# Prologue rescheduling: full-width K/V projection of the first own half, and a uniform ACT/DVE split of the transpose evacuations across the steps

A Trainium2 kernel in raw Bass for eight cores, reviewed for correctness before it was run.

## The reference

~~~python
import numpy as np
import jax
import jax.numpy as jnp
def _softmax(x, axis=-1):
    return jax.nn.softmax(x, axis=axis)
def _gelu(x):
    return jax.nn.gelu(x, approximate=True)
def _silu(x):
    return jax.nn.silu(x)
def _sigmoid(x):
    return jax.nn.sigmoid(x)
def _layernorm(x, axis=-1, eps=1e-5):
    m = jnp.mean(x, axis=axis, keepdims=True)
    v = jnp.var(x, axis=axis, keepdims=True)
    return (x - m) / jnp.sqrt(v + eps)
def _scatter_add(tgt, idx, src, axis=0):
    return tgt.at[idx].add(src)
def _segment_sum(src, seg, n):
    return jax.ops.segment_sum(src, seg, n)
kernel_name = 'mk_prb_d1_jaxref_4096_2d658f'
def setup_inputs(seed: int = 0):
    np.random.seed(seed)
    _w = jnp.asarray
    def _L0_attn_setup():
        import jax, jax.numpy as jnp
        import numpy as np
        H = 32
        DH = 128
        WINDOW = 512
        SCALE = 1.0 / float(np.sqrt(DH))
        ROPE_BASE = 10000.0
        def _rope_cache(S, D, base=ROPE_BASE):
            inv_freq = 1.0 / base ** (np.arange(0, D, 2, dtype=np.float32) / D)
            t = np.arange(S, dtype=np.float32)
            f = np.outer(t, inv_freq)
            cos = np.zeros((S, D), dtype=np.float32)
            sin = np.zeros((S, D), dtype=np.float32)
            cos[:, 0::2] = np.cos(f)
            cos[:, 1::2] = np.cos(f)
            sin[:, 0::2] = np.sin(f)
            sin[:, 1::2] = np.sin(f)
            return (jnp.asarray(cos), jnp.asarray(sin))
        def _rotate_half(x):
            h = x.shape[-1] // 2
            return jnp.concatenate([-x[..., h:], x[..., :h]], axis=-1)
        def _sliding_window_attn(Q, K, V, scale, window):
            B, Hh, S, D = Q.shape
            out = jnp.zeros_like(Q)
            half = window // 2
            for i in range(0, S, half):
                end = min(i + window, S)
                Qw = Q[:, :, i:end]
                Kw = K[:, i:end]
                Vw = V[:, i:end]
                scores = jnp.einsum('bhqd,bkd->bhqk', Qw, Kw) * scale
                attn = jax.nn.sigmoid(scores)
                attn = attn / jnp.sum(attn, axis=-1, keepdims=True)
                wout = jnp.einsum('bhqk,bkd->bhqd', attn, Vw)
                if i == 0:
                    out = out.at[:, :, i:end].set(wout)
                else:
                    oe = min(i + half, S)
                    alpha = jnp.linspace(0.0, 1.0, oe - i, dtype=Q.dtype).reshape(1, 1, -1, 1)
                    blended = (1.0 - alpha) * out[:, :, i:oe] + alpha * wout[:, :, :oe - i]
                    out = out.at[:, :, i:oe].set(blended)
                    if oe < end:
                        out = out.at[:, :, oe:end].set(wout[:, :, oe - i:])
            return out
        key = jax.random.key(seed)
        k0, k1, k2, k3, k4 = jax.random.split(key, 5)
        B, S, HD = (8, 1024, 4096)
        x = jax.random.normal(k0, (B, S, HD), dtype=jnp.float32)
        Wq = jax.random.normal(k1, (HD, HD), dtype=jnp.float32) * 0.02
        Wk = jax.random.normal(k2, (DH, HD), dtype=jnp.float32) * 0.02
        Wv = jax.random.normal(k3, (DH, HD), dtype=jnp.float32) * 0.02
        Wo = jax.random.normal(k4, (HD, HD), dtype=jnp.float32) * 0.02
        return {'x': x, 'Wq': Wq, 'Wk': Wk, 'Wv': Wv, 'Wo': Wo}
    _L0_attn_in = _L0_attn_setup()
    def _L0_ffn_setup():
        import jax, jax.numpy as jnp
        import numpy as np
        WBITS = 4
        ZERO = 2.0 ** (WBITS - 1)
        def _dequant(q, s):
            g = q.shape[0] // s.shape[0]
            scale_full = jnp.repeat(s, g, axis=0)
            return (q.astype(s.dtype) - ZERO) * scale_full
        key = jax.random.key(seed)
        ks = jax.random.split(key, 7)
        H, I = (4096, 11008)
        G = 128
        x = jax.random.normal(ks[0], (4, 2048, H), dtype=jnp.float32)
        gate_q = jax.random.randint(ks[1], (H, I), 0, 2 ** WBITS, dtype=jnp.int32)
        up_q = jax.random.randint(ks[2], (H, I), 0, 2 ** WBITS, dtype=jnp.int32)
        down_q = jax.random.randint(ks[3], (I, H), 0, 2 ** WBITS, dtype=jnp.int32)
        gate_s = jax.random.uniform(ks[4], (H // G, I), dtype=jnp.float32) * 0.01
        up_s = jax.random.uniform(ks[5], (H // G, I), dtype=jnp.float32) * 0.01
        down_s = jax.random.uniform(ks[6], (I // G, H), dtype=jnp.float32) * 0.01
        return {'x': x, 'gate_q': gate_q, 'gate_s': gate_s, 'up_q': up_q, 'up_s': up_s, 'down_q': down_q, 'down_s': down_s}
    _L0_ffn_in = _L0_ffn_setup()
    _d = {
        "L0_attn_x": _L0_attn_in["x"],
        "L0_attn_Wq": _L0_attn_in["Wq"],
        "L0_attn_Wk": _L0_attn_in["Wk"],
        "L0_attn_Wv": _L0_attn_in["Wv"],
        "L0_attn_Wo": _L0_attn_in["Wo"],
        "L0_ffn_gate_q": _L0_ffn_in["gate_q"],
        "L0_ffn_gate_s": _L0_ffn_in["gate_s"],
        "L0_ffn_up_q": _L0_ffn_in["up_q"],
        "L0_ffn_up_s": _L0_ffn_in["up_s"],
        "L0_ffn_down_q": _L0_ffn_in["down_q"],
        "L0_ffn_down_s": _L0_ffn_in["down_s"],
    }
    _x0 = _d["L0_attn_x"]
    _d["L0_attn_x"] = jax.random.normal(jax.random.fold_in(jax.random.key(seed), 1), (1, 8192, 4096), dtype=_x0.dtype)
    del _x0
    return _d
def reference(L0_attn_x, L0_attn_Wq, L0_attn_Wk, L0_attn_Wv, L0_attn_Wo, L0_ffn_gate_q, L0_ffn_gate_s, L0_ffn_up_q, L0_ffn_up_s, L0_ffn_down_q, L0_ffn_down_s):
    def _L0_attn_ref(x, Wq, Wk, Wv, Wo):
        import jax, jax.numpy as jnp
        import numpy as np
        H = 32
        DH = 128
        WINDOW = 512
        SCALE = 1.0 / float(np.sqrt(DH))
        ROPE_BASE = 10000.0
        def _rope_cache(S, D, base=ROPE_BASE):
            inv_freq = 1.0 / base ** (np.arange(0, D, 2, dtype=np.float32) / D)
            t = np.arange(S, dtype=np.float32)
            f = np.outer(t, inv_freq)
            cos = np.zeros((S, D), dtype=np.float32)
            sin = np.zeros((S, D), dtype=np.float32)
            cos[:, 0::2] = np.cos(f)
            cos[:, 1::2] = np.cos(f)
            sin[:, 0::2] = np.sin(f)
            sin[:, 1::2] = np.sin(f)
            return (jnp.asarray(cos), jnp.asarray(sin))
        def _rotate_half(x):
            h = x.shape[-1] // 2
            return jnp.concatenate([-x[..., h:], x[..., :h]], axis=-1)
        def _sliding_window_attn(Q, K, V, scale, window):
            B, Hh, S, D = Q.shape
            out = jnp.zeros_like(Q)
            half = window // 2
            for i in range(0, S, half):
                end = min(i + window, S)
                Qw = Q[:, :, i:end]
                Kw = K[:, i:end]
                Vw = V[:, i:end]
                scores = jnp.einsum('bhqd,bkd->bhqk', Qw, Kw) * scale
                attn = jax.nn.sigmoid(scores)
                attn = attn / jnp.sum(attn, axis=-1, keepdims=True)
                wout = jnp.einsum('bhqk,bkd->bhqd', attn, Vw)
                if i == 0:
                    out = out.at[:, :, i:end].set(wout)
                else:
                    oe = min(i + half, S)
                    alpha = jnp.linspace(0.0, 1.0, oe - i, dtype=Q.dtype).reshape(1, 1, -1, 1)
                    blended = (1.0 - alpha) * out[:, :, i:oe] + alpha * wout[:, :, :oe - i]
                    out = out.at[:, :, i:oe].set(blended)
                    if oe < end:
                        out = out.at[:, :, oe:end].set(wout[:, :, oe - i:])
            return out
        B, S, HD = x.shape
        Q = (x @ Wq.T).reshape(B, S, H, DH).transpose(0, 2, 1, 3)
        K = x @ Wk.T
        V = x @ Wv.T
        cos, sin = _rope_cache(S, DH)
        Qr = Q * cos + _rotate_half(Q) * sin
        Kr = K * cos + _rotate_half(K) * sin
        out = _sliding_window_attn(Qr, Kr, V, SCALE, WINDOW)
        out = out.transpose(0, 2, 1, 3).reshape(B, S, HD)
        return out @ Wo.T
    def _L0_ffn_ref(x, gate_q, gate_s, up_q, up_s, down_q, down_s):
        import jax, jax.numpy as jnp
        import numpy as np
        WBITS = 4
        ZERO = 2.0 ** (WBITS - 1)
        def _dequant(q, s):
            g = q.shape[0] // s.shape[0]
            scale_full = jnp.repeat(s, g, axis=0)
            return (q.astype(s.dtype) - ZERO) * scale_full
        Wg = _dequant(gate_q, gate_s)
        Wu = _dequant(up_q, up_s)
        Wd = _dequant(down_q, down_s)
        g = jnp.einsum('bsh,hi->bsi', x, Wg)
        u = jnp.einsum('bsh,hi->bsi', x, Wu)
        return jnp.einsum('bsi,ih->bsh', jax.nn.silu(g) * u, Wd)
    x = L0_attn_x
    xn = _layernorm(x, axis=-1)
    x = x + _L0_attn_ref(xn, L0_attn_Wq, L0_attn_Wk, L0_attn_Wv, L0_attn_Wo) + _L0_ffn_ref(xn, L0_ffn_gate_q, L0_ffn_gate_s, L0_ffn_up_q, L0_ffn_up_s, L0_ffn_down_q, L0_ffn_down_s)
    return x
~~~

## The kernel before

This version passed the check below.

Parts that the change does not touch are left out, as marked.

~~~python
import contextlib
import math
import numpy as np
import ml_dtypes
import concourse.bass as bass
import concourse.mybir as mybir
from concourse.bass_utils import run_bass_kernel_spmd
F32 = mybir.dt.float32
BF16 = mybir.dt.bfloat16
I32 = mybir.dt.int32
I16 = mybir.dt.int16
AF = mybir.ActivationFunctionType
ALU = mybir.AluOpType
NCORE = 8
S = 8192
D = 4096
NH = 32
DH = 128
NJ = 32
TOWN = 1024
THALO = 1536
NIC = 86
NHS = 8
NTC = 8
SCALE = 1.0 / math.sqrt(DH)
EPS = 1e-5
BF16NP = ml_dtypes.bfloat16
ENGS = ("sync", "gpsimd", "tensor", "vector", "scalar")
NYA = 32
NYB = 32
NYC = NIC - NYA - NYB
_kept = iter(range(NYA + NYB))
_streamed = iter(range(NYA + NYB, NIC))
ORD = [next(_streamed) if n % 4 == 3 or n == NIC - 1 else next(_kept)
       for n in range(NIC)]
FEAT = (32 * np.arange(128)[None, :] + np.arange(NJ)[:, None]).reshape(-1)
SEG = [0] * 42 + [1] * 42 + [2] * 2
# ... lines 38 to 51 left out
QBLK = [(0, 1), (0, 2), (0, 3), (1, 4), (2, 4), (3, 4)]
SGROUPS = [
# ... lines 54 to 58 left out
VW = 130
class Sem:
    def __init__(self, stack, nc, name):
        self.h = stack.enter_context(nc.semaphore(name))
        self.v = 0
class Prog:
    def __init__(self):
        self.items = {e: [] for e in ENGS}
        self.passed = {e: {} for e in ENGS}
    def op(self, eng, emit, waits=(), sem=None, n=1):
        need = []
        for s, v in waits:
            if v > self.passed[eng].get(s, 0):
                self.passed[eng][s] = v
                need.append((s.h, v))
        tok = None
        if sem is not None:
            sem.v += n
            tok = (sem, sem.v)
        self.items[eng].append((need, emit, sem, n))
        return tok
    def run(self, nc):
        def replay(obj, recs):
            for need, emit, sem, n in recs:
                for h, v in need:
                    obj.wait_ge(h, v)
                ins = emit(obj)
                if sem is not None:
                    ins.then_inc(sem.h, n)
        with nc.Block() as blk:
# ... lines 89 to 96 left out
def build_nc():
    nc = bass.Bass("TRN2", target_bir_lowering=False)
    def din(name, shape, dt):
        return nc.dram_tensor(name, shape, dt, kind="ExternalInput").ap()
# ... lines 101 to 113 left out
    t_y = nc.dram_tensor("y", [NTC, 128, D], F32, kind="ExternalOutput").ap()
    t_xa = nc.dram_tensor("xa", [NTC, 128, D], F32, kind="Internal").ap()
    t_ysp = nc.dram_tensor("ysp", [NIC - NYA, 128, TOWN], BF16,
                           kind="Internal").ap()
    BASE = 16512
    A_WR = BASE
    A_XNT = A_WR + 32768
# ... lines 121 to 124 left out
    wr = [sb(f"wr{i}", [128, 2048], BF16, A_WR + 4096 * i) for i in range(8)]
    xnt = sb("xnt", [128, NJ * TOWN], BF16, A_XNT)
    yb = sb("yb", [128, NYB * TOWN], BF16, A_XNT)
    NXS = 4
# ... lines 129 to 141 left out
    A_QR = o
# ... lines 143 to 156 left out
    A_PT = o
# ... lines 158 to 177 left out
    NXO = 8
# ... lines 179 to 186 left out
    NYT = 3
# ... lines 188 to 193 left out
    NYR = 7
# ... lines 195 to 199 left out
    with st:
        ps = st.enter_context(nc.psum_tensor("ps", [128, 4096], F32))
# ... lines 202 to 220 left out
        P = Prog()
        def pe(emit, waits=(), inc=True):
            return P.op("tensor", emit, waits, s_pe if inc else None)
        def dve(emit, waits=()):
            return P.op("vector", emit, waits, s_dve)
        def act(emit, waits=()):
            return P.op("scalar", emit, waits, s_act)
        def dma(eng, out, in_, waits, sm):
# ... lines 229 to 236 left out
        H_Q = 4
        H_O = len(halves)
# ... lines 239 to 241 left out
        H_G = len(halves)
# ... lines 243 to 246 left out
        H_D = len(halves)
# ... lines 248 to 251 left out
        NHALF = len(halves)
        NPH = (NIC + 3) // 4
# ... lines 254 to 256 left out
        sd_landed = {}
        def w_load(i, waits=()):
            src, n = halves[i]
            sl = i % 8
# ... lines 261 to 266 left out
        def w_release(i, tok):
            if i + 8 < NHALF:
                w_load(i + 8, [tok])
        NG = 22
        def su_load(g, waits):
# ... lines 272 to 274 left out
        def sd_load(hs, seg, waits):
            if hs < NHS:
                sd_landed[(hs, seg)] = dma("sync", sdn[seg][:, :],
                                           t_sdn[hs, seg], waits, s_sd[seg])
        def dq_op(w, scale, waits):
            n, c = w.shape[-1], scale.shape[-1]
            w3 = w.rearrange("p (a c) -> p a c", c=c)
            s3 = scale.unsqueeze(1).broadcast_to([128, n // c, c])
            return dve(lambda v: v.scalar_tensor_tensor(
                w3, w.bitcast(I16).rearrange("p (a c) -> p a c", c=c), -8.0,
                s3, ALU.add, ALU.mult), waits)
        def dequant(i):
# ... lines 287 to 290 left out
            if i < H_D:
                ic, which = (i - H_G) // 4, (i - H_G) // 2 % 2
                g, c = ic // 4, which * 512 + ic % 4 * 128
                w_ready[i] = dq_op(w[:, 0:n], su[g % 2][:, c:c + 128],
                                   [w_landed[i], su_landed[g]])
# ... lines 296 to 309 left out
        XORD = [2, 3, 4, 5, 6, 7, 8, 9, 0, 1, 10, 11]
        x_landed = {}
        x_norm = {}
        def x_load(n):
            if n == 0:
                x_piece[:] = [dma("sync", xst[0][:, c * 1024:(c + 1) * 1024],
                                  t_xs[XORD[0]][:, c * 1024:(c + 1) * 1024],
                                  [], s_x[0] if c == 3 else s_xp[c])
                              for c in range(4)]
                x_landed[0] = x_piece[3]
                return
            waits = [x_tr[n - NXS]] if n >= NXS else []
            x_landed[n] = dma("sync", xst[n % NXS][:, :], t_xs[XORD[n]],
                              waits, s_x[n % NXS])
        x_piece = []
        id_landed = dma("scalar", ident[:, :], t_ident, [], s_id)
        for n in range(NXS):
            x_load(n)
        epst_set = dve(lambda v: v.memset(epst[:, :], EPS))
        xt_i = 0
        xt_evac = {}
        def tr_bank():
            nonlocal xt_i
            xt_i += 1
            return 4 + xt_i % 4
        def x_stats(n, between=()):
            x, p2 = xst[n % NXS], n % 2
            between = dict(between)
            for c in range(8):
                t = dve(lambda v, c=c: v.bn_stats(
                    bst[p2][:, c * 6:(c + 1) * 6],
                    x[:, c * 512:(c + 1) * 512]),
                    [x_piece[c // 2] if n == 0 else x_landed[n]])
                if c in between:
                    between[c]()
            x_stat[n] = dve(lambda v: v.bn_aggr(mv[p2][:, :], bst[p2][:, :]),
                            [t])
        x_stat = {}
        x_half = {}
        x_scale = {}
        def x_root(n):
            p2 = n % 2
            x_sd[n] = act(lambda s: s.activation(
                sd[p2][:, :], mv[p2][:, 1:2], AF.Sqrt, bias=epst[:, :],
                scale=1.0), [x_stat[n], epst_set])
        x_sd = {}
        def x_rstd(n):
            p2 = n % 2
            t = dve(lambda v: v.reciprocal(rstd[p2][:, :], sd[p2][:, :]),
                    [x_sd[n]])
            x_scale[n] = dve(lambda v: v.scalar_tensor_tensor(
                nmr[p2][:, :], mv[p2][:, 0:1], -1.0, rstd[p2][:, :],
                ALU.mult, ALU.mult), [t])
        def x_normal(n):
            x, p2 = xst[n % NXS], n % 2
            w = D // 2 if n in (0, 11) else D
            for c in range(0, D, w):
                x_norm[n] = act(lambda s, c=c: s.activation(
                    xnb[n % NXS][:, c:c + w], x[:, c:c + w], AF.Identity,
                    bias=nmr[p2][:, :], scale=rstd[p2][:, :]),
                    [x_scale[n]] + ([x_norm[n]] if c else []))
                x_half[(n, c // 2048)] = x_norm[n]
        def x_turn(n):
            for jb in range(4):
                b = tr_bank()
                def tr(t, jb=jb, b=b):
                    for k in range(8):
                        j = jb * 8 + k
                        ins = t.transpose(
                            bankbf(b)[:, k * 128:(k + 1) * 128],
                            xnb[n % NXS][:, j * 128:(j + 1) * 128],
                            ident[:, :])
                    return ins
                t_tr = pe(tr, [x_half.get((n, jb // 2), x_norm[n]),
                               id_landed] + bank_free[b])
                turned[(n, jb)] = b, t_tr
            x_tr[n] = t_tr
            if n + NXS < 12:
                x_load(n + NXS)
        turned = {}
        def x_copy(n, eng, *jbs):
            ti = XORD[n]
            if 2 <= ti < 10:
                dst, w, off = xnt, TOWN, (ti - 2) * 128
            else:
                dst, w, off = xnth[ti // 10], 256, (ti % 2) * 128
            d3 = dst[:, :].rearrange("p (j t) -> p j t", t=w)
            for jb in jbs:
                b, t_tr = turned[(n, jb)]
                oap = d3[:, jb * 8:(jb + 1) * 8, off:off + 128]
                iap = bankbf(b).rearrange("p (j t) -> p j t", t=128)
                if eng is act:
                    ev = act(lambda s, oap=oap, iap=iap: s.activation(
                        oap, iap, AF.Copy, bias=0.0, scale=1.0), [t_tr])
                else:
                    ev = dve(lambda v, oap=oap, iap=iap: v.tensor_copy(
                        oap, iap), [t_tr])
                bank_free[b] = [ev]
                xt_evac.setdefault(n, []).append(ev)
        x_tr = {}
        rt_free = []
        def rope_steps(dst, src, cos, sin, waits, done):
            n = src.shape[-1]
            dve(lambda v: v.tensor_tensor(rt1[:, 0:n], src, cos, ALU.mult),
                waits + rt_free)
            dve(lambda v: v.tensor_tensor(rt2[64:128, 0:n], src[0:64, :],
                                          sin[0:64, :], ALU.mult))
            yield
            t_src = dve(lambda v: v.tensor_tensor(
                rt2[0:64, 0:n], src[64:128, :], sin[64:128, :], ALU.mult))
            t = dve(lambda v: v.tensor_tensor(dst, rt1[:, 0:n], rt2[:, 0:n],
                                              ALU.add), [t_src])
            rt_free[:] = [t]
            done(t_src, t)
        k_ready = {}
        v_ready = []
        def kv_half(rhs, n, which, half, waits=(), b=None, c0=0):
            b = 2 + which if b is None else b
            i = 2 * which + half
            def mm(t):
                for j in range(half * 16, half * 16 + 16):
                    ins = t.matmul(
                        bank(b)[:, c0:c0 + n],
                        wr[i][:, (j % 16) * 128:(j % 16 + 1) * 128],
                        rhs(j), start=(j == 0), stop=(j == NJ - 1))
                return ins
            return pe(mm, list(waits) + [w_ready[i]]
                      + (bank_free[b] if half == 0 else []), inc=half == 1)
        def k_finish(t_k, n, kcol, cos, sin, c_landed, b=2):
            def done(t_src, t):
                bank_free[b] = [t_src]
                for kc in range(kcol // 128, (kcol + n) // 128):
                    k_ready[kc] = t
            return rope_steps(krt[:, kcol:kcol + n], bank(b)[:, 0:n], cos,
                              sin, [t_k, c_landed], done)
        def v_copy(t_v, n, b=3):
            nonlocal vt_full
            vt_full = act(lambda s: s.activation(
                vt[:, 0:n], bank(b)[:, 0:n], AF.Copy, bias=0.0, scale=1.0),
                [t_v] + v_tr)
            bank_free[b] = [vt_full]
        vt_full = None
        v_tr = []
        def v_finish(n, kcol):
            b = tr_bank()
            def vtr(te):
                for k in range(n // 128):
                    ins = te.transpose(bankbf(b)[:, k * 128:(k + 1) * 128],
                                       vt[:, k * 128:(k + 1) * 128],
                                       ident[:, :])
                return ins
            t_tr = pe(vtr, [vt_full] + bank_free[b])
            v_tr[:] = [t_tr]
            k0 = kcol // 128
            ev = act(lambda s: s.activation(
                vaug[:, :].rearrange("p (k n) -> p k n", n=VW)[
                    :, k0:k0 + n // 128, 0:128],
                bankbf(b)[:, 0:n].rearrange("p (k n) -> p k n", n=128),
                AF.Copy, bias=0.0, scale=1.0), [t_tr])
            bank_free[b] = [ev]
            v_ready.append(ev)
        q_tok = {}
        rope_tok = {}
        def q_part(h, g):
            ts, half = g // 2, g % 2
            i = H_Q + 2 * h + half
            def mm(t):
                for k in range(16):
                    j = half * 16 + k
                    ins = t.matmul(
                        bank(ts)[:, :], wr[i % 8][:, k * 128:(k + 1) * 128],
                        xnt[:, j * TOWN + ts * 512:j * TOWN + ts * 512 + 512],
                        start=(j == 0), stop=(j == NJ - 1))
                return ins
            t = pe(mm, [w_ready[i]] + xnt_ready[ts]
                   + (bank_free[ts] if half == 0 else []))
            if ts == 1:
                w_release(i, t)
            if half == 1:
                q_tok[(h, ts)] = t
        def q_rope(h, ts, part):
            c = ts * 512 + part * 256
            waits = [q_tok[(h, ts)], c1_landed]
            if (h - 3, 3) in sc_tok:
                waits.append(sc_tok[(h - 3, 3)])
            def done(t_src, t):
                bank_free[ts] = [t_src]
                rope_tok[(h, 2 * ts + part)] = t
            yield from rope_steps(
                qr[h % 3][:, c:c + 256],
                bank(ts)[:, part * 256:part * 256 + 256],
                cosq[:, c:c + 256], sinq[:, c:c + 256], waits, done)
        sc_tok = {}
        xnt_ready = {0: [], 1: []}
        def evacuated(n):
            return xt_evac[n]
        def own(ts):
            return lambda j: xnt[:, j * TOWN + ts * 512:
                                 j * TOWN + ts * 512 + 512]
        def halo(side):
            return lambda j: xnth[side][:, j * 256:j * 256 + 256]
        def rest(*steps):
            for st_ in steps:
                for _ in st_:
                    pass
        def kv_pair(which, pair, waits=()):
            c = pair * 256
            rhs = lambda j: xnt[:, j * TOWN + c:j * TOWN + c + 256]
            kv_half(rhs, 256, which, 0, waits, c0=c)
            return kv_half(rhs, 256, which, 1, c0=c)
        def step(n, at2=None, at4=None, at6=None):
            def scale():
                x_rstd(n - 1)
                x_normal(n - 1)
            def bank0():
                x_copy(n - 2, dve, 0)
            between = {1: scale, 2: at2, 3: bank0 if n in (6, 7, 8) else None,
                       4: at4, 6: at6}
            x_stats(n, {c: f for c, f in between.items() if f is not None})
            x_root(n)
            x_turn(n - 1)
            x_copy(n - 1, act, *((1, 2, 3) if n < 8 else (0, 1, 2, 3)))
        def both(r):
            return lambda: next(r, None), lambda: next(r, None)
        w_load(0, [x_landed[2]])
        w_load(1, [x_landed[2]])
        w_load(2, [x_landed[3]])
        w_load(3, [x_landed[3]])
        x_stats(0)
        x_root(0)
        x_rstd(0)
        x_normal(0)
        c1_landed = dma("scalar", c1[:, :], t_c1, [], s_c1)
        c2_landed = dma("scalar", c2[:, :], t_c2, [], s_c2)
        for n in (1, 2, 3):
            x_stats(n)
            x_root(n)
            x_turn(n - 1)
            x_copy(n - 1, dve, 0)
            x_rstd(n)
            x_normal(n)
            x_copy(n - 1, act, 1, 2, 3)
        kv_pair(0, 0, evacuated(1))
        x_turn(3)
        x_stats(4, {3: lambda: x_copy(3, dve, 0)})
        x_copy(3, act, 1, 2, 3)
        x_root(4)
        kv_pair(1, 0)
        xnt_ready[0] = evacuated(3)
        t_k = kv_pair(0, 1, xnt_ready[0])
        step(5)
        w_load(4, [x_landed[5]])
        w_load(5, [x_landed[5]])
        t_v = kv_pair(1, 1)
        step(6)
        rope = k_finish(t_k, 512, 256, cosq[:, 0:512], sinq[:, 0:512],
                        c1_landed)
        step(7, None, *both(rope))
        rest(rope)
        q_part(0, 0)
        v_copy(t_v, 512)
        step(8)
        w_load(6, [x_landed[10]])
        w_load(7, [x_landed[10]])
        v_finish(512, 256)
        q_part(0, 1)
        rope = q_rope(0, 0, 0)
        step(9, None, *both(rope))
        rest(rope)
        xnt_ready[1] = evacuated(7)
        kv_half(own(1), 512, 0, 0, xnt_ready[1])
        t_k = kv_half(own(1), 512, 0, 1)
        rope = q_rope(0, 0, 1)
        step(10, None, *both(rope))
        rest(rope)
        kv_half(own(1), 512, 1, 0)
        t_v = kv_half(own(1), 512, 1, 1)
        rope = k_finish(t_k, 512, 768, cosq[:, 512:1024],
                        sinq[:, 512:1024], c1_landed)
        step(11, None, *both(rope))
        x_rstd(11)
        x_normal(11)
        rest(rope)
        v_copy(t_v, 512)
        kv_half(halo(0), 256, 0, 0, evacuated(9))
        t_k = kv_half(halo(0), 256, 0, 1)
        v_finish(512, 768)
        x_turn(11)
        x_copy(11, act, 1, 3)
        x_copy(11, dve, 0, 2)
        kv_half(halo(0), 256, 1, 0)
        t_v = kv_half(halo(0), 256, 1, 1)
        v_copy(t_v, 256)
        pt_free = {0: [t_v], 1: []}
        rest(k_finish(t_k, 256, 0, cosh[:, 0:256], sinh[:, 0:256],
                      c2_landed))
        q_part(0, 2)
        v_finish(256, 0)
        q_part(0, 3)
        rest(q_rope(0, 1, 0), q_rope(0, 1, 1))
        v_ready.append(dve(lambda v: v.tensor_copy(
            vaug[:, :].rearrange("p (k n) -> p k n", n=VW)[:, :, 128:130],
            vm.rearrange("p (k n) -> p k n", n=2)), [c2_landed]))
        PTOFF = []
        c0 = 0
        for grp in SGROUPS:
            for kc, q0, n in grp:
                PTOFF.append((c0, q0))
                c0 += n
        sg_tok = {}
        av_tok = {}
        comb = {}
        at_ready = {}
        def scores(h, g):
            def mm(t):
                col = 0
                for kc, q0, n in SGROUPS[g]:
                    d0 = 0
                    while d0 < n:
                        m = min(n - d0, 512 - (col + d0) % 512)
                        ins = t.matmul(
                            ps[:, 1024 + col + d0:1024 + col + d0 + m],
                            krt[:, kc * 128:(kc + 1) * 128],
                            qr[h % 3][:, q0 + d0:q0 + d0 + m],
                            start=True, stop=True)
                        d0 += m
                    col += n
                return ins
            last_q = max(q0 + n for _, q0, n in SGROUPS[g])
            t = pe(mm, [rope_tok[(h, p)] for p in range(last_q // 256)]
                   + [k_ready[kc] for kc, _, _ in SGROUPS[g]]
                   + bank_free[2] + bank_free[3] + bank_free[4])
            sc_tok[(h, g)] = t
            if g == 0 and h >= 2:
                pt_free[h % 2] = [av_tok[(h - 2, 3)]]
            t = act(lambda s: s.activation(
                pt[h % 2][:, g * 1536:(g + 1) * 1536], ps[:, 1024:2560],
                AF.Sigmoid, bias=0.0, scale=SCALE), [t] + pt_free[h % 2])
            sg_tok[(h, g)] = t
            for b in (2, 3, 4):
                bank_free[b] = [t]
        def av(h, b, between):
            def mm(t):
                for qi in range(2):
                    qc = 2 * b + qi
                    for part in range(3):
                        for k2 in range(2):
                            kc = 2 * (b + part) + k2
                            off, q0 = PTOFF[kc]
                            ins = t.matmul(
                                ps[:, (5 + qi) * 512 + part * VW:
                                   (5 + qi) * 512 + part * VW + VW],
                                pt[h % 2][:, off + qc * 128 - q0:
                                          off + qc * 128 - q0 + 128],
                                vaug[:, kc * VW:(kc + 1) * VW],
                                start=(k2 == 0), stop=(k2 == 1))
                return ins
            t = pe(mm, [sg_tok[(h, 3)]] + v_ready + bank_free[5]
                   + bank_free[6])
            av_tok[(h, b)] = t
            p2 = b % 2
            r = ps[:, 2560 + 128:]
            sums = bass.AP(r.tensor, r.offset,
                           [r.ap[0], [512, 2], [VW, 2], [VW, 2]])
            v3 = lambda x: x[:, :].rearrange("p (c t) -> p c t", t=2)
            t = dve(lambda v: v.tensor_reduce(
                v3(dd[p2]), sums, mybir.AxisListType.X, ALU.add), [t])
            t = dve(lambda v: v.reciprocal(rc[p2][:, :], dd[p2][:, :]), [t])
            t_w = dve(lambda v: v.tensor_tensor(
                ww[p2][:, :], rc[p2][:, :], blend[:, 4 * b:4 * b + 4],
                ALU.mult), [t])
            dve(lambda v: v.tensor_reduce(
                w12[p2][:, :], v3(ww[p2]), mybir.AxisListType.X, ALU.add),
                [t_w])
            ap = lambda qi, part: ps[:, (5 + qi) * 512 + part * VW:
                                     (5 + qi) * 512 + part * VW + 128]
            for qi in range(2):
                t_c = act(lambda s, qi=qi: s.activation(
                    ct[qi][:, :], ap(qi, 0), AF.Identity, bias=0.0,
                    scale=ww[p2][:, 2 * qi:2 * qi + 1]), [t_w])
            next(between, None)
            t1 = (s_dve, s_dve.v)
            for qi in range(2):
                dve(lambda v, qi=qi: v.scalar_tensor_tensor(
                    ct[qi][:, :], ap(qi, 1), w12[p2][:, qi:qi + 1],
                    ct[qi][:, :], ALU.mult, ALU.add), [t1, t_c])
            t2 = (s_dve, s_dve.v)
            tr = [tr_tok[(h, b - 2)]] if b >= 2 else (
                [tr_tok[(h - 1, b + 2)]] if h else [])
            for qi in range(2):
                t = dve(lambda v, qi=qi: v.scalar_tensor_tensor(
                    ac[p2][:, qi * 128:(qi + 1) * 128], ap(qi, 2),
                    ww[p2][:, 2 * qi + 1:2 * qi + 2], ct[qi][:, :],
                    ALU.mult, ALU.add), [t2] + tr)
            bank_free[5] = [t]
            bank_free[6] = [t]
            comb[(h, b)] = t
            for _ in between:
                pass
        tr_tok = {}
        def av_tr(h, b):
            def mm(t):
                for qi in range(2):
                    qc = 2 * b + qi
                    ins = t.transpose(bankbf(7)[:, qc * 128:(qc + 1) * 128],
                                      ac[b % 2][:, qi * 128:(qi + 1) * 128],
                                      ident[:, :])
                return ins
            tr_tok[(h, b)] = pe(mm, [comb[(h, b)]]
                                + (bank_free[7] if b == 0 else []))
            if b == 3:
                t = act(lambda s: s.activation(
                    at[:, h * TOWN:(h + 1) * TOWN], bankbf(7), AF.Copy,
                    bias=0.0, scale=1.0), [tr_tok[(h, b)]])
                bank_free[7] = [t]
                at_ready[h] = t
        NFK = 28
        def o_fill(tc, k0, k1):
            def mm(t):
                for k in range(k0, k1):
                    i = H_O + k // 4
                    ins = t.matmul(
                        bank(tc), at[:, k * TOWN + tc * 128:
                                     k * TOWN + tc * 128 + 128],
                        wr[i % 8][:, k % 4 * 512:k % 4 * 512 + 512],
                        start=(k == 0), stop=False)
                return ins
            pe(mm, [w_ready[H_O + k // 4] for k in range(k0, k1)]
               + [at_ready[k1 - 1]] + (bank_free[tc] if k0 == 0 else []),
               inc=False)
        def ropes(h, g):
            if g == 4:
                h, g = h + 1, 0
            if g < 2 and 0 < h < NH:
                return q_rope(h, 1, g)
            if g >= 2 and h + 1 < NH:
                return q_rope(h + 1, 0, g - 2)
            return iter(())
        fills = {}
        for tc in range(2):
            for n in range(2):
                fills[(NH - 1, 2 * tc + n)] = [
                    (tc, n * NFK // 2, (n + 1) * NFK // 2)]
        for g in range(4):
            fills[(NH, g)] = [(2 + g, 0, NFK * 3 // 4)] if g < 3 else [
                (2 + n, NFK * 3 // 4, NFK) for n in range(3)]
        xo_tok = {}
        xo_landed = {}
        def xo_load(src, hs, extra=(), eng="scalar"):
            for tc in range(NTC):
                xo_landed[tc] = dma(
                    eng, xo[tc][:, :],
                    src[tc][:, hs * 512:(hs + 1) * 512],
                    xo_tok[tc] + list(extra), s_xo[tc])
        scores(0, 0)
        q_part(1, 0)
        scores(0, 1)
        kv_half(halo(1), 256, 0, 0, evacuated(11), 5)
        t_k = kv_half(halo(1), 256, 0, 1, b=5)
        rest(k_finish(t_k, 256, 1280, cosh[:, 256:512], sinh[:, 256:512],
                      c2_landed, 5))
        scores(0, 2)
        kv_half(halo(1), 256, 1, 0, b=6)
        t_v = kv_half(halo(1), 256, 1, 1, b=6)
        v_copy(t_v, 256, 6)
        for i in range(4):
            w_release(i, t_k if i < 2 else t_v)
        q_part(1, 1)
        v_finish(256, 1280)
        scores(0, 3)
        rest(ropes(0, 2))
        q_part(1, 2)
        rest(ropes(0, 3))
        q_part(1, 3)
        rest(ropes(0, 4))
        pt_free[1] = [t_k, t_v, v_ready[-1], k_ready[11], v_ready[0]]
        for h in range(1, NH + 1):
            if h == NH:
                xo_tok.update({tc: [av_tok[(NH - 2, 3)], sc_tok[(NH - 1, 3)]]
                               for tc in range(NTC)})
                xo_load(t_xs[2:10], 0, eng="sync")
            for g in range(4):
                if h < NH:
                    scores(h, g)
                if h + 1 < NH:
                    q_part(h + 1, g)
                for fill in fills.get((h, g), []):
                    o_fill(*fill)
# ... lines 798 to 804 left out
        def xo_evac(dst, hs):
            for tc in range(NTC):
                t = dve(lambda v, tc=tc: v.tensor_tensor(
                    xo[tc][:, :], bank(tc), xo[tc][:, :], ALU.add),
                    [xo_landed[tc], pass_tok[(hs, tc)]])
# ... lines 810 to 861 left out
        yt_free = {i: [] for i in range(NYT)}
        pend = None
        yc_landed = {}
        yc_n = 0
# ... lines 866 to 874 left out
        for ic in range(NIC):
            par = ic % 2
            for which in range(2):
                i0 = H_G + ic * 4 + which * 2
                dequant(i0 + 4)
                dequant(i0 + 5)
                if which == 0 and pend is not None:
                    pic, sl, toks = pend
                    ysp_stored[pic] = dma("sync", t_ysp[pic - NYA],
                                          yt[sl][:, :], toks, s_yt[sl])
                    yt_free[sl] = [ysp_stored[pic]]
                    pend = None
                if which == 0 and ic == NIC - 1:
                    su_read = w_ready[H_D - 1]
                    yc_free = {n: r2_free if n == 0 else
# ... lines 890 to 894 left out
                for ts in range(2):
                    b = 4 * par + 2 * which + ts
                    for half in range(2):
                        i = i0 + half
                        def mm(t, i=i, b=b, half=half, ts=ts):
                            for k in range(16):
                                j = half * 16 + k
                                ins = t.matmul(
                                    bank(b),
                                    wr[i % 8][:, k * 128:(k + 1) * 128],
                                    xnt[:, j * TOWN + ts * 512:
                                        j * TOWN + ts * 512 + 512],
                                    start=(j == 0), stop=(j == NJ - 1))
# ... lines 908 to 913 left out
                    outs.append(t)
                if which == 0:
                    si = []
                    for ts in range(2):
# ... lines 918 to 920 left out
                        elif ic == 0:
                            waits += attn_done + [at_ready[NH - 1]]
                        t = act(lambda s, ts=ts, par=par: s.activation(
                            sg[par][:, ts * 512:(ts + 1) * 512],
                            bank(4 * par + ts), AF.Silu, bias=0.0,
                            scale=1.0), waits)
                        bank_free[4 * par + ts] = [t]
                        si.append(t)
                else:
# ... lines 930 to 934 left out
                    for ts in range(2):
                        b = 4 * par + 2 + ts
                        t = dve(lambda v, ts=ts, par=par, b=b, dst=dst, c=c:
                                v.tensor_tensor(
                                    dst[:, c + ts * 512:c + ts * 512 + 512],
# ... lines 940 to 1035 left out
def kernel(L0_attn_x, L0_attn_Wq, L0_attn_Wk, L0_attn_Wv, L0_attn_Wo,
# ... lines 1037 to 1056 left out
    sut = np.zeros((22, 128, 2, 4, 128), np.float32)
    for which, s in enumerate((gate_s, up_s)):
        s = np.repeat(s[:, hid], 4, axis=0).reshape(128, NIC, 128)
        for ic in range(NIC):
            sut[ic // 4, :, which, ic % 4] = s[:, ic]
    sut = sut.reshape(22, 128, 1024)
    sdt = np.ascontiguousarray(
# ... lines 1064 to 1085 left out
    for c in range(NCORE):
# ... lines 1087 to 1099 left out
        sinb = np.concatenate([sinT[64:], -sinT[:64]], 0).astype(BF16NP)
        vmask = np.repeat(vpad.reshape(12, 128).T[:, :, None], 2, 2)
        in_maps.append(dict(
            xs=xs.reshape(12, 128, D), wqt=wqt, wkt=wkt, wvt=wvt, wot=wot,
# ... lines 1104 to 1119 left out
~~~

## The change

The change simplifies the normalisation, transpose and K/V prologue. The 256-column `kv_pair` projections are replaced by 512-column `kv_half(own(0), ...)` passes, so each weight slice serves a full bank. In steps 6 to 11, DVE takes the first of the four transposed banks of an x tile one step later, between `bn_stats` calls, while ACT takes the other three. `q_part(0, 1)` and the loads of `wr[6]` and `wr[7]` move earlier to keep TensorE and the DMA queues fed.

~~~diff
--- before.py
+++ after.py
@@ -511,25 +511,20 @@
         def rest(*steps):
             for st_ in steps:
                 for _ in st_:
                     pass
-        def kv_pair(which, pair, waits=()):
-            c = pair * 256
-            rhs = lambda j: xnt[:, j * TOWN + c:j * TOWN + c + 256]
-            kv_half(rhs, 256, which, 0, waits, c0=c)
-            return kv_half(rhs, 256, which, 1, c0=c)
         def step(n, at2=None, at4=None, at6=None):
             def scale():
                 x_rstd(n - 1)
                 x_normal(n - 1)
             def bank0():
                 x_copy(n - 2, dve, 0)
-            between = {1: scale, 2: at2, 3: bank0 if n in (6, 7, 8) else None,
+            between = {1: scale, 2: at2, 3: bank0 if n > 5 else None,
                        4: at4, 6: at6}
             x_stats(n, {c: f for c, f in between.items() if f is not None})
             x_root(n)
             x_turn(n - 1)
-            x_copy(n - 1, act, *((1, 2, 3) if n < 8 else (0, 1, 2, 3)))
+            x_copy(n - 1, act, 1, 2, 3)
         def both(r):
             return lambda: next(r, None), lambda: next(r, None)
         w_load(0, [x_landed[2]])
         w_load(1, [x_landed[2]])
@@ -548,32 +543,32 @@
             x_copy(n - 1, dve, 0)
             x_rstd(n)
             x_normal(n)
             x_copy(n - 1, act, 1, 2, 3)
-        kv_pair(0, 0, evacuated(1))
         x_turn(3)
         x_stats(4, {3: lambda: x_copy(3, dve, 0)})
         x_copy(3, act, 1, 2, 3)
         x_root(4)
-        kv_pair(1, 0)
-        xnt_ready[0] = evacuated(3)
-        t_k = kv_pair(0, 1, xnt_ready[0])
         step(5)
         w_load(4, [x_landed[5]])
         w_load(5, [x_landed[5]])
-        t_v = kv_pair(1, 1)
+        xnt_ready[0] = evacuated(3)
+        kv_half(own(0), 512, 0, 0, xnt_ready[0])
+        t_k = kv_half(own(0), 512, 0, 1)
         step(6)
+        kv_half(own(0), 512, 1, 0)
+        t_v = kv_half(own(0), 512, 1, 1)
         rope = k_finish(t_k, 512, 256, cosq[:, 0:512], sinq[:, 0:512],
                         c1_landed)
         step(7, None, *both(rope))
         rest(rope)
         q_part(0, 0)
         v_copy(t_v, 512)
+        q_part(0, 1)
         step(8)
-        w_load(6, [x_landed[10]])
-        w_load(7, [x_landed[10]])
         v_finish(512, 256)
-        q_part(0, 1)
+        w_load(6, [x_landed[7]])
+        w_load(7, [x_landed[7]])
         rope = q_rope(0, 0, 0)
         step(9, None, *both(rope))
         rest(rope)
         xnt_ready[1] = evacuated(7)
@@ -589,8 +584,9 @@
         step(11, None, *both(rope))
         x_rstd(11)
         x_normal(11)
         rest(rope)
+        x_copy(10, dve, 0)
         v_copy(t_v, 512)
         kv_half(halo(0), 256, 0, 0, evacuated(9))
         t_k = kv_half(halo(0), 256, 0, 1)
         v_finish(512, 768)
~~~

## The check

The check is the build for the chip, then a run in the instruction-level simulator with its race detector on. The run must end, and the outputs must be finite and agree with the reference within bounds. The ways it can end:

A. it passes
B. a data race: two accesses to the same memory (SBUF, PSUM or DRAM) that nothing orders, a PSUM bank conflict among them
C. a semaphore race: a wait that different increments can meet, or an increment or clear that is not ordered with a wait and can change what the wait sees
D. deadlock or hang: instructions wait on each other for ever, whether the build finds the cycle, the simulator stops, or the run times out
E. NaN or inf turns up in an output or on the way
F. wrong values: finite, but they differ from the reference by more than the check allows
G. a read of memory that was never written or still holds another tile's data, or an access out of bounds
H. the build refuses the kernel: no space, an operand or instruction that the hardware rules do not allow, or a check of the builder such as low-precision accumulation
I. the chip stops the program with an error

## The review, before the run

**Deferred bank-0 copies against bank reuse (highest risk).** `tr_bank()` rotates through banks 4 to 7. A new writer is ordered only by `bank_free[b]`, and `x_copy` updates that entry when the copy is recorded. A deferred copy is therefore safe only if no call takes that bank in between.

Inside `step` this holds. `bank0` records `x_copy(n - 2, dve, 0)` at c == 3, before `x_turn(n - 1)` asks for banks. The other user of `tr_bank()` is `v_finish`.

Count the calls up to the first `v_finish`:
- `x_turn(0)` to `x_turn(7)` make 32 calls. The last four have `xt_i` = 29, 30, 31, 32, which gives banks 5, 6, 7, 4. So `turned[(7, 0)]` is bank 5.
- Step 8 now records only `x_copy(7, act, 1, 2, 3)`. The jb 0 copy of tile 7 waits for step 9.
- `v_finish(512, 256)` follows step 8 directly. It gets `xt_i` = 33, which is bank 5 again.

At that point `bank_free[5]` still holds the event of `x_copy(6, dve, 0)`. The transposes of `v_finish` wait on `[vt_full] + bank_free[b]`, that is, on the ACT copy into `vt` and on tile 6's evacuation. Neither covers tile 7's data in bank 5. The four V transposes write bf16 columns 0 to 511 of that bank.

In step 9, `x_copy(7, dve, 0)` reads all 1024 columns, waiting only on tile 7's own `t_tr`.

Other edges that could order the two:
- DVE reaches the read after `x_landed[9]` (a DMA gated by `x_tr[5]`) and `x_sd[8]` (recorded on ACT before `v_finish`).
- The rope pieces come at c == 4 and 6, after the read.
- `v_finish` cannot wait for a token that is created later.

So a PE write and a DVE read of the same PSUM bytes are unordered. The before version had ACT copy `(0, 1, 2, 3)` from step 8 on, so bank 5 was covered.

The consequence is real as well. PE runs `v_finish` straight after `x_turn(7)`, while DVE still has statistics to do. Feature blocks j = 0..3 of `xnt` for own tokens 896..1023 can receive V data. The Trainium skill's PSUM page also says that a TensorE write and a VectorE read in one bank and quadrant at the same time collide.

**Second `v_finish`.** `x_turn(8)` to `x_turn(10)` use calls 34 to 45, so tile 10's jb 0 is bank 6. `v_finish(512, 768)` is call 46, also bank 6. Here the added `x_copy(10, dve, 0)` is recorded first, so it is safe.

**Bank 5 in `x_turn(8)`, jb 3.** It waits on the DVE copy. It also follows `v_finish`'s ACT evacuation through `x_norm[8]`, which ACT issues later. Safe.

**K/V of own half 0.** `evacuated(3)` contains the DVE event and three ACT events, and earlier tiles precede them on those engines. 512 fp32 columns fill exactly one bank, with K in bank 2 and V in bank 3. Start and stop flags span 32 matmuls per bank. Safe.

**`xnt_ready[1] = evacuated(7)`.** It is taken after step 9, so it includes the late DVE copy. `evacuated(9)` is taken after step 11 and includes `x_copy(9, dve, 0)`. `evacuated(11)` has a DVE event later than tile 10's copy. Safe.

**`q_part(0, 1)` moved up.** It uses `wr[5]`, loaded after step 5, and `xnt` columns 0 to 511, already ready. It continues bank 0's open group. Safe.

**Loads of `wr[6]` and `wr[7]`.** This is their first fill. The earlier gate `x_landed[7]` only changes DMA pacing. Safe.

**Progress.** Every new wait names a token recorded earlier, so the change adds no cycle. Semaphore totals stay consistent because `Prog.op` counts them. Shapes and dtypes are those of paths already in use.

Least trust: `v_finish(512, 256)` directly after `step(8)`.

Chances: A 4, B 86, C 1, D 1, E 1, F 5, G 1, H 0.5, I 0.5.

Forecast: B

## The result

The version failed with a data race.

~~~text
PsumBankConflict: PSUM bank conflict (core 0): PE WRITE(ps) and the earlier DVE READ(ps) both use PSUM bank 5, partitions 0-31, and nothing orders them: the earlier instruction is DVE instruction #116 and engine PE is only synchronized with DVE instructions through #104. Two engines may not access one 2048-byte PSUM bank within the same 32-partition quadrant at the same time, reads included and whether or not their bytes overlap (here partitions 0-127 on DVE and 0-127 on PE): the bank is one single-ported RAM per partition and the hardware does not arbitrate. On trn2 the NEFF runs to completion and NRT reports TRAINIUM_NC_ERROR_TYPE_PSUM_COLLISION (NRT_EXEC_COMPLETED_WITH_ERR, code 1004), a colliding read can return corrupted data and a colliding Activation or DVE write is mostly dropped; measured for every pairing of a PE write, an Activation read or write and a DVE read or write in one block, clean across quadrants and across banks. Order the two with a semaphore wait, or put them on different banks. (neuron-cc's scheduler fences such pairs, in a pass concourse does not run; Tile serializes the accesses to each PSUM bank.)
Prior Instruction I-27346 : DVE TensorCopy out=[dt.bfloat16@xnt_51_set+896:[[32768, 128], [1024, 8], [1, 128]]] in=[dt.bfloat16@ps_set+5120:[[8192, 128], [1, 1024]]]  update:S[s_dve]++1
Current Instruction I-2479 :  PE Matmult out=[dt.bfloat16@ps_set+5120:[[8192, 128], [1, 128]]] in=[dt.bfloat16@ident_sb_64_set:[[128, 128], [1, 128]], dt.bfloat16@vt_90_set:[[512, 128], [1, 128]]] start_tensor_calc=True stop_tensor_calc=True is_transpose=True tile_size=(128, 128) tile_position=(0, 0) 
~~~

## The repair

A later version passed the same check. Against the failing version:

~~~diff
--- before.py
+++ after.py
@@ -444,20 +444,19 @@
                               sin, [t_k, c_landed], done)
         def v_copy(t_v, n, b=3):
             nonlocal vt_full
             vt_full = act(lambda s: s.activation(
                 vt[:, 0:n], bank(b)[:, 0:n], AF.Copy, bias=0.0, scale=1.0),
                 [t_v] + v_tr)
             bank_free[b] = [vt_full]
         vt_full = None
         v_tr = []
-        def v_finish(n, kcol):
-            b = tr_bank()
+        def v_finish(n, kcol, b=3):
             def vtr(te):
                 for k in range(n // 128):
                     ins = te.transpose(bankbf(b)[:, k * 128:(k + 1) * 128],
                                        vt[:, k * 128:(k + 1) * 128],
                                        ident[:, :])
                 return ins
             t_tr = pe(vtr, [vt_full] + bank_free[b])
             v_tr[:] = [t_tr]
             k0 = kcol // 128
@@ -560,26 +559,26 @@
         rope = k_finish(t_k, 512, 256, cosq[:, 0:512], sinq[:, 0:512],
                         c1_landed)
         step(7, None, *both(rope))
         rest(rope)
         q_part(0, 0)
         v_copy(t_v, 512)
         q_part(0, 1)
         step(8)
         v_finish(512, 256)
-        w_load(6, [x_landed[7]])
-        w_load(7, [x_landed[7]])
         rope = q_rope(0, 0, 0)
         step(9, None, *both(rope))
         rest(rope)
         xnt_ready[1] = evacuated(7)
         kv_half(own(1), 512, 0, 0, xnt_ready[1])
         t_k = kv_half(own(1), 512, 0, 1)
+        w_load(6, [x_landed[9]])
+        w_load(7, [x_landed[9]])
         rope = q_rope(0, 0, 1)
         step(10, None, *both(rope))
         rest(rope)
         kv_half(own(1), 512, 1, 0)
         t_v = kv_half(own(1), 512, 1, 1)
         rope = k_finish(t_k, 512, 768, cosq[:, 512:1024],
                         sinq[:, 512:1024], c1_landed)
         step(11, None, *both(rope))
         x_rstd(11)
@@ -765,19 +764,19 @@
         rest(k_finish(t_k, 256, 1280, cosh[:, 256:512], sinh[:, 256:512],
                       c2_landed, 5))
         scores(0, 2)
         kv_half(halo(1), 256, 1, 0, b=6)
         t_v = kv_half(halo(1), 256, 1, 1, b=6)
         v_copy(t_v, 256, 6)
         for i in range(4):
             w_release(i, t_k if i < 2 else t_v)
         q_part(1, 1)
-        v_finish(256, 1280)
+        v_finish(256, 1280, 6)
         scores(0, 3)
         rest(ropes(0, 2))
         q_part(1, 2)
         rest(ropes(0, 3))
         q_part(1, 3)
         rest(ropes(0, 4))
         pt_free[1] = [t_k, t_v, v_ready[-1], k_ready[11], v_ready[0]]
         for h in range(1, NH + 1):
             if h == NH:
~~~

## Which parts matter

Each of these was run through the same check:

- only the part of the repair at lines 453 to 454 (from `def v_finish(n, kcol):`) of the failing version: passed the check
- only the part of the repair at lines 577 to 577 (from `rope = q_rope(0, 0, 1)`) of the failing version: failed with a data race ("RaceCondition: Single-core race (core 0) / WRITE(wr6_49) without proper synchronization with prior op WRITE(wr6_49) that updates s_w6 to 16, but this WRITE only waited on s_w6 >= 0. Both are SDMA packets (numbered per (queue, engine) ring, over the whole run, in the order their producers registered them): prior is packets on SWDGE queue 0 (qPoolDynamic) engines 0,1,2,3,4,5,6,7,8,9,10,11,12,13,14,15 (#6 on engine 0); current is packets on SWDGE queue 0 (qPoolDynamic) engines 0,1,2,3,4,5,6,7,8,9,10,11,12,13,14,15 (#8 on engine 0): same ring (engine 0), but")

## Why

The fault lies between `bank0 if n > 5 else None`, `x_copy(n - 1, act, 1, 2, 3)` and the unchanged `b = tr_bank()` inside `v_finish`. With the new split, every step leaves the jb 0 bank of its newest tile unevacuated until the next step, or, after step 11, until the added `x_copy(10, dve, 0)`. `v_finish(512, 256)`, called straight after `step(8)`, draws its bank from the same rotation.

**Which bank.** `tr_bank()` returns `4 + xt_i % 4`. `x_turn(0)` to `x_turn(7)` make 32 calls. Call 29 gives tile 7, jb 0, bank 5. Call 33 is `v_finish(512, 256)`, and it also gets bank 5. The message agrees: the DVE source is `ps_set+5120` in bf16, byte 10240, the start of bank 5. Its destination offset 896 is `(9 - 2) * 128`, and `XORD[7]` is 9. The PE instruction transposes `vt` into the same address.

**What PE waited for.** When `v_finish` is recorded, `bank_free[5]` still names the previous evacuation of bank 5, `x_copy(6, dve, 0)`. The jb 0 copy of tile 7 has not been recorded, so it has no token. The visible DVE operations give exact numbers:
- The `epst` memset, tile 0 and the loop over tiles 1 to 3 bring the count to 48.
- `x_stats(4)` with its copy makes 58, `step(5)` makes 69 and `step(6)` makes 81.
- `step(7)` with four rope operations makes 97.
- In `step(8)`, two stats, two of `x_rstd(7)` and two more stats make 103. The copy of tile 6 is #104.
- The rest of `step(8)` ends at #109. The same pattern in `step(9)` puts `x_copy(7, dve, 0)` at #116.

These are the two numbers in the message: the read is #116, and PE is synchronized only through #104. In the other direction, the copy waits only on tile 7's own `t_tr`, which precedes `v_finish` in PE's stream. Nothing else visible orders the two accesses.

The version before the change was covered because step 8 had ACT copy `(0, 1, 2, 3)`. Bank 5 then had a fresh token before `v_finish` was recorded.

**The repair.** The part that matters is `def v_finish(n, kcol, b=3):` with `b = tr_bank()` removed. Applied alone, it passed. The transposes of `v_finish(512, 256)` now go to bank 3, where `v_copy(t_v, 512)` has set `bank_free[b] = [vt_full]`. The next V projection into bank 3 waits for the ACT evacuation that `v_finish` records.

In the code shown, the rotation now serves only `x_turn`, so jb 0 of every tile lands on bank 5. `bank0` records its copy before `x_turn(n - 1)` takes that bank again. This cures the fault: the two accesses no longer share a bank, and the next writer of bank 5 waits for #116.

**Parts that do not matter.** The later load of `wr[6]` and `wr[7]` is not needed, since lines 453 to 454 passed with the loads in their old place. Applying only the insertion at line 577 keeps the earlier loads too. Each buffer is then filled twice, and the second write of `wr[6]` has no ordering wait. That accounts for the `wr6` message, which is an artefact of taking half of a move and says nothing about bank 5. `v_finish(256, 1280, 6)` is not needed either: the passing partial run used the default bank 3 there.

**Not settled.** The run does not show values, so whether `xnt` was ever corrupted is unknown. Giving step 8 back its four ACT copies and dropping `x_copy(7, dve, 0)` from step 9 might also remove the conflict; not run.

## On a chip

Yes, if timing lets the two meet: the Trainium skill's PSUM page reports that a TensorE write and a VectorE read in one bank and quadrant at the same time raise `PSUM_COLLISION`, and that the colliding read returns wrong data. By the code, if the V transposes go wholly first, the tile 7 copy puts V data into `xnt`; if the read finishes first there is no harm. No run on a chip is shown.

## The review in hindsight

The review was right, and the deciding step was counting the calls: "`v_finish(512, 256)` follows step 8 directly. It gets `xt_i` = 33, which is bank 5 again." It then saw that `bank_free[5]` still held `x_copy(6, dve, 0)`, and looked for any other edge before calling the pair unordered. The tool's #104 and #116 are exactly those two copies. Its clearing of the `wr[6]` and `wr[7]` loads fits the partial run that passed. That run also moved the second `v_finish` to bank 3, so it does not test the clearing of that call.

One remark goes further than the run shows. "PE runs `v_finish` straight after `x_turn(7)`, while DVE still has statistics to do" leans on PE writing first. The message names the DVE read as the earlier access, so the bad values it described are a possible order and not the one reported. The missing edge is the same either way.

## What to carry to other kernels

When an evacuation is deferred past the point where it used to be recorded, list every caller of the shared bank allocator between the bank's fill and the deferred read, not only the loop that defers it. A free-list entry updated at recording time still names the previous reader until the new one is recorded, so a caller that draws that bank in the gap waits on a stale token. Count the rotation with real numbers, or move the occasional user to a bank outside the rotation, as the passing repair did with bank 3, and check which tokens guard that bank. When only part of a moved load is applied, check that the buffer is not filled twice.
